# A change to a kernel

A Trainium2 kernel in raw Bass. Each change is traced through the code before it is run; then its result is given, and at the end why.

## The inputs

From the reference program:

~~~python
kernel_name = 'mk_audio_tower_d2_tok_audfeat256_r4_ff097e'
~~~

The reference program's inputs, by name, type and shape:

~~~text
x: float32 [16, 4, 256]
L0_tok_W1: float32 [64, 4]
L0_tok_b1: float32 [64]
L0_tok_W2: float32 [64, 64]
L0_tok_b2: float32 [64]
L0_tok_W3: float32 [64, 4]
L0_tok_b3: float32 [64]
L0_tok_W4: float32 [64, 64]
L0_tok_b4: float32 [64]
L0_attn_Wq: float32 [64, 64]
L0_attn_Wk: float32 [64, 64]
L0_attn_Wv: float32 [64, 64]
L0_attn_w_mlp: float32 [32]
L0_attn_b_mlp: float32 [1]
L0_ffn_router_w: float32 [8, 64]
L0_ffn_w1: float32 [8, 64, 64]
L0_ffn_b1: float32 [8, 64]
L0_ffn_w2: float32 [8, 64, 64]
L0_ffn_b2: float32 [8, 64]
L1_attn_time_w: float32 [512]
L1_attn_time_mix_k: float32 [1, 1, 64]
L1_attn_time_mix_v: float32 [1, 1, 64]
L1_attn_time_mix_r: float32 [1, 1, 64]
L1_attn_Wk: float32 [64, 64]
L1_attn_Wv: float32 [64, 64]
L1_attn_Wr: float32 [64, 64]
L1_attn_Wo: float32 [64, 64]
L1_ffn_W_gat: float32 [64, 16]
L1_ffn_att_src: float32 [4, 4]
L1_ffn_att_dst: float32 [4, 4]
L1_ffn_b_gat: float32 [16]
L1_ffn_ln_gamma: float32 [16]
L1_ffn_ln_beta: float32 [16]
L1_ffn_W1: float32 [4, 64, 128]
L1_ffn_b1: float32 [4, 128]
L1_ffn_W2: float32 [4, 128, 64]
L1_ffn_b2: float32 [4, 64]
L1_ffn_edge_index: int32 [2, 262144]
~~~

## The kernel

This version passes the check below. Parts that the changes do not touch are left out, as marked.

~~~python
import concourse.bass as bass
from concourse import mybir
from contextlib import ExitStack
P = 128
def audio_tower(nc, t):
    f32 = mybir.dt.float32
    ALU = mybir.AluOpType
    ACT = mybir.ActivationFunctionType
    AX = mybir.AxisListType
    ds = bass.ds
    NB, L, D = 8, 256, 64
    COLS = NB * L
    CH = 512
    NCH = COLS // CH
    TILES = COLS // P
    STEPS = 8
    G = 2
    NG = 2 * G
    QT = 32
    TPP = L // QT
    NR = 16
    E = 8
    EPS = 1e-5
    BIG = 1e30
    E1, HEADS = 4, 4
    f16, i32 = mybir.dt.float16, mybir.dt.int32
    NE = 262144
    EPP = NE // P
    GEN = EPP
    M = 4096
    NQ = M // P
    COUNT_IN = 16
    HT = 32
    XC = 104
    XT = 2 * XC
    RC = 16
    WL = 192
    GR, GS = 4, 56
    QG = NQ // GR
    ARENA = 34200
    K_MAX, K_SUM = 26, 20
    ctx = ExitStack()
    with ctx:
        def sb(name, shape, dt=f32):
            return ctx.enter_context(nc.sbuf_tensor(name, shape, dt))
        def sem(name):
            return ctx.enter_context(nc.semaphore(name))
        ps = ctx.enter_context(nc.psum_tensor("ps", [P, 8, CH], f32))
        arena = sb("arena", [P, ARENA])
        off = [0]
        def carve(shape, dt=f32):
            n = 1
            for d in shape:
                n *= d
            words = n * (2 if dt == f16 else 4) // 4
            a = arena[:, off[0]:off[0] + words]
            off[0] += words
            assert off[0] <= ARENA, off[0]
            a = a if dt == f32 else a.bitcast(dt)
            names = "abcd"[:len(shape)]
            if len(shape) > 1:
                a = a.rearrange("p (%s) -> p %s" % (" ".join(names), " ".join(names)), **dict(zip(names, shape)))
            return a
        h, dev, sq, nrm = [carve([COLS]) for _ in range(4)]
        x_sb = carve([COLS])[0:8]
        wt_sb = sb("wt_sb", [8, 2 * P])
        w_sb = sb("w_sb", [P, t["wmat"].shape[1]])
        c_sb = sb("c_sb", [P, t["cols"].shape[1]])
        slide = sb("slide", [P, 60])
        eye = sb("eye", [P, P])
        dyn = sb("dyn", [P, 8])
        rstd_t = sb("rstd_t", [P, 2 * TILES])
        a_sb = carve([COLS])
        up = carve([2, NB, L + 2])
        dn = carve([2, NB, L + 2])
        AFTER_TOK = [off[0]]
        q_sb = a_sb
        k_sb = dn[:, :, :, :].rearrange("p a b l -> p (a b l)")[:, 0:COLS]
        nq_sb, nk_sb = dev, sq
        v_sb = carve([TILES, P])
        relu = carve([NR, L])
        sc = sb("sc", [P, 2, L])
        st = sb("st", [P, 2, 4])
        vp = sb("vp", [P, 2, P])
        pT = sb("pT", [P, 2, 2, P])
        ao = sb("ao", [P, P])
        router = sb("router", [P, 16])
        moe_w = sb("moe_w", [P, 2, E, P])
        moe_b2 = sb("moe_b2", [16, P])
        pick = sb("pick", [16, E, P])
        rank_w = sb("rank_w", [P, E])
        lg, eq, s1, l2, s2 = [carve([2 * TILES, E]) for _ in range(5)]
        m1, mr = sb("m1", [P, 2 * TILES]), sb("mr", [P, 2 * TILES])
        cmbF = carve([COLS])[0:16]
        gbuf = carve([2, CH])
        gs = carve([2, CH])
        rk_raw = sb("rk_raw", [P, 3, P])
# ... lines 98 to 105 left out
        rw = carve([2, 2, L])
        off[0] = 4 * COLS
        hg, num, gtmp = [carve([NQ, 16]) for _ in range(3)]
        a_self, a_dst, a_top, a_y, den, e_self, e_alias, aliased = [carve([NQ, HEADS]) for _ in range(8)]
# ... lines 110 to 113 left out
        GATH_AT = [off[0]]
# ... lines 115 to 117 left out
        pn = carve([GR, QG, GS])
        T1_AT = [off[0]]
        t1 = carve([HEADS, QG, GS])
        t2 = carve([4, QG, GS])
# ... lines 122 to 127 left out
        outY = carve([TILES, 2, D])
        c_mask = arena[:, GATH_AT[0]:GATH_AT[0] + NQ * P].rearrange("p (q e) -> p q e", q=NQ)
        assert GATH_AT[0] + NQ * P <= T1_AT[0]
        c_pick = arena[:, COLS:COLS + NQ * P].rearrange("p (q e) -> p q e", q=NQ)
        c_diag = outY.rearrange("p t h f -> p (t h f)")[:, 0:6 * P].rearrange("p (r e) -> p r e", r=6)
        c_rhs = outY.rearrange("p t h f -> p (t h f)")[:, 6 * P:6 * P + NQ * 20].rearrange("p (q v) -> p q v", q=NQ)
        c_hot = outY.rearrange("p t h f -> p (t h f)")[:, 6 * P + NQ * 20:7 * P + NQ * 20]
        d_lo, d_hi = sb("d_lo", [P, EPP], f16), sb("d_hi", [P, EPP], f16)
        iota_x = sb("iota_x", [P, 64, HT], f16)[:, :, :]
        off[0] = COLS
        hot_lo = [carve([64, HT], f16) for _ in range(2)]
        hot_hi = [carve([64, HT], f16) for _ in range(2)]
        assert off[0] <= 3 * COLS
        off[0] = COLS
        e_src, e_dst, e_lo = [carve([EPP], i32) for _ in range(3)]
        assert off[0] <= 4 * COLS
        e_key = a_sb
        off[0] = AFTER_TOK[0]
        e_q, e_tmp = carve([EPP], i32), carve([EPP])
        off[0] = AFTER_TOK[0]
        hot = carve([XT, P], f16)
        off[0] = COLS
        slot_hot = [carve([2, WL], f16) for _ in range(4)]
        x_key = carve([XT])
# ... lines 152 to 157 left out
        hot_off = carve([XT // RC, P], f16)
        assert off[0] <= 4 * COLS
        w_gat = sb("w_gat", [P, 32])
        grow = sb("grow", [P, 5, 16])
# ... lines 162 to 166 left out
        table = nc.dram_tensor("gat_table", (M, 16), f32, kind="Internal").ap()
        q1f = sb("q1f", [P, GR * GS])
        table2 = nc.dram_tensor("gat_dst_table", (M, 8), f32, kind="Internal").ap()
# ... lines 170 to 189 left out
        hsb = sb("hsb", [64, 2, 64])
        nd = sb("nd", [P, NQ])
        s_key = sb("s_key", [P, GR, GS])
        s_idx = sb("s_idx", [P, GR * GS], i32)
        bad = sb("bad", [P, 4])
        W = {n: w_sb[:, i * P:(i + 1) * P] for i, n in enumerate(
            ["tok2", "tok4", "q", "k", "v", "mean"])}
        C = {n: c_sb[:, i:i + 1] for i, n in enumerate(["b1", "b2", "b3", "b4", "b_mlp", "mixk", "mixv", "mixr"] + ["moe_b1_%d" % e for e in range(E)])}
        s_w = sem("weights_loaded")
        s_c = sem("edge_constants_loaded")
        s_x = sem("x_loaded")
        dve_done = sem("dve_done")
        recip_done = sem("recip_done")
        vp_ready = sem("vp_ready")
        bias_ready, tok_a, tok_mm, tok_sum, tok_relu, tok_out_mm, h_tok = [sem(n) for n in (
            "bias_ready", "tok_a", "tok_mm", "tok_sum", "tok_relu", "tok_out_mm", "h_tok")]
        ln_mean, ln_dev, ln_sq, ln_var, ln_std, ln_rstd, ln_spread, ln_out = [
            sem("ln_" + n) for n in ("mean", "dev", "sq", "var", "std", "rstd", "spread", "out")]
        qk_mm, qk_copied, v_mm, v_copied = sem("qk_mm"), sem("qk_copied"), sem("v_mm"), sem("v_copied")
        relu_dve, relu_act, relu_used = sem("relu_dve"), sem("relu_act"), sem("relu_used")
        score_mm, score_read, max_ready, exp_ready, prob_ready = [sem(n) for n in (
            "score_mm", "score_read", "max_ready", "exp_ready", "prob_ready")]
        prob_T, pT_copied, pv_mm, ao_copied, ao_T, h_attn = [sem(n) for n in (
            "prob_T", "pT_copied", "pv_mm", "ao_copied", "ao_T", "h_attn")]
        lg_mm, ex_in, ex_done, cmb_ready, cmb_T, cmb_copied = [sem(n) for n in (
            "lg_mm", "ex_in", "ex_done", "cmb_ready", "cmb_T", "cmb_copied")]
        moe_hid, moe_bc, moe_gelu, moe_scaled, moe_used, moe_acc, h_moe = [sem(n) for n in (
            "moe_hid", "moe_bc", "moe_gelu", "moe_scaled", "moe_used", "moe_acc", "h_moe")]
        rk_scaled, rk_mm, rk_clip, rk_exp, rk_kv, rk_sums, rk_r, rk_sig, rk_gated, rk_y, h_rwkv = [sem(n) for n in (
            "rk_scaled", "rk_mm", "rk_clip", "rk_exp", "rk_kv", "rk_sums", "rk_r", "rk_sig", "rk_gated", "rk_y", "h_rwkv")]
        s_w2 = sem("late_weights_loaded")
        s_w3 = sem("last_weights_loaded")
        flag_in, flag_all, flag_ready, dve_tail, dve_live, gs_in, gs_out = [sem(n) for n in (
            "flag_in", "flag_all", "flag_ready", "dve_tail", "dve_live", "gs_in", "gs_out")]
        c_loaded, c_keyed, c_gathered, c_diagonal, c_rows, c_chain, c_tabled, c_table_written = [sem(n) for n in (
            "c_loaded", "c_keyed", "c_gathered", "c_diagonal", "c_rows", "c_chain", "c_tabled", "c_table_written")]
        c_free, c_paced, c_finished = sem("c_free"), sem("c_paced"), sem("c_finished")
        c_exp_in, c_exp_out, c_operands, c_summed = [sem(n) for n in ("c_exp_in", "c_exp_out", "c_operands", "c_summed")]
        gathered = [sem("gathered%d" % g) for g in range(GR)]
        gat_mm, hg_ready, hc_loaded, table_written, ge_in, ge_out, f_hid, f_gelu, f_out, f_copied, ones_ready = [sem(n) for n in (
            "gat_mm", "hg_ready", "hc_loaded", "table_written", "ge_in", "ge_out", "f_hid", "f_gelu", "f_out", "f_copied", "ones_ready")]
        outT_mm, outT_copied, s_out = sem("outT_mm"), sem("outT_copied"), sem("s_out")
        block = ctx.enter_context(nc.Block())
        out_v = t["out"].rearrange("(h b) l f -> h (b l) f", h=2).rearrange("h (t p) f -> p t h f", p=P)
        def ch(x, c):
            return x[:, c * CH:(c + 1) * CH]
        def seqs(x, k, c, off):
            return x[:, k, 2 * c:2 * c + 2, off:off + L]
        def seq_ps(b):
            return ps[:, b, :].rearrange("p (b l) -> p b l", b=2)
        LN_IN = [(h_tok, lambda c: c + 1), (h_attn, lambda c: 4 * (c + 1)), (h_moe, lambda c: c + 1),
                 (h_rwkv, lambda c: 2 * (c + 1))]
        def normed(k, c):
            return seqs(up, 0, c, 1) if k == 2 else ch(nrm, c)
        def cols2(x, k):
            return x.rearrange("p (b l) -> p b l", b=2) if k == 2 else x
        ON_ACT = [int(e % 5 in (1, 3)) for e in range(QT)]
        N_ACT = sum(ON_ACT)
        N_DVE = QT - N_ACT
        BEFORE = [sum(ON_ACT[:e]) for e in range(QT)]
        def query(e):
            return 8 * (e % 4) + e // 4
        def relu_free(eng, T, e):
            if isinstance(T, int):
                if T * QT + e - NR + 1 > 0:
                    eng.wait_ge(relu_used, T * QT + e - NR + 1)
            else:
                eng.wait_ge(relu_used, T * QT + (e - NR + 1))
        def wait(eng, s, v):
            if not isinstance(v, int) or v > 0:
                eng.wait_ge(s, v)
        e_loaded, e_digits, e_hot, e_hot_used, e_count, e_hsb, e_nd, e_nd_mm = [sem(n) for n in (
            "e_loaded", "e_digits", "e_hot", "e_hot_used", "e_count", "e_hsb", "e_nd", "e_nd_mm")]
        x_hot, x_count, x_cnt, x_off, x_slot, x_slot_used, x_routed, e_iota, e_done = [sem(n) for n in (
            "x_hot", "x_count", "x_cnt", "x_off", "x_slot", "x_slot_used", "x_routed", "e_iota", "e_done")]
        def live_edges_by_column(dve):
            ts, tt, stt = nc.vector.tensor_scalar, nc.vector.tensor_tensor, nc.vector.scalar_tensor_tensor
            att_s = grow[:, 0, :]
            PER = [K_MAX, K_SUM]
            base = [0, GEN * K_MAX + 8]
            def chained(pas, t_):
                n = [0]
                def link(ins):
                    n[0] += 1
                    ins.then_inc(c_chain, 1)
                    dve.wait_ge(c_chain, t_ * PER[pas] + (base[pas] + n[0]))
                return link, n
# ... lines 277 to 289 left out
            def source_scores(link, out_):
                link(tt(c_t[:, :], c_g[:, :], att_s, ALU.mult))
                link(nc.vector.reduce_sum(out_, c_t[:, :].rearrange("p (h e) -> p h e", h=HEADS), AX.X))
            nc.vector.memset(c_f[:, 3:4], 0.0).then_inc(c_free, 1)
            with dve.Fori(0, GEN) as t_:
                link, n = chained(0, t_)
                decode(link, 0, t_)
# ... lines 297 to 308 left out
                for hd in range(HEADS):
                    row = ps[:, hd // 3, (hd % 3) * P:(hd % 3 + 1) * P]
                    link(tt(c_pick, c_mask, row.unsqueeze(1).to_broadcast([P, NQ, P]), ALU.add))
                    link(nc.vector.reduce_max(c_top[:, :], c_pick, AX.X))
                    link(tt(a_top[:, :, hd], a_top[:, :, hd], c_top[:, :], ALU.max))
                assert n[0] == K_MAX, n[0]
            n = [GEN * K_MAX]
            def link(ins):
                n[0] += 1
                ins.then_inc(c_chain, 1)
                dve.wait_ge(c_chain, n[0])
            link(tt(a_y, a_top, a_dst, ALU.add))
            link(stt(a_top.rearrange("p q h -> p (q h)"), a_y.rearrange("p q h -> p (q h)"), 0.2,
                     a_y.rearrange("p q h -> p (q h)"), ALU.mult, ALU.max))
            link(nc.vector.memset(num, 0.0))
            link(nc.vector.memset(den, 0.0))
# ... lines 325 to 328 left out
            nc.vector.memset(c_row[:, 1, :], 0.0).then_inc(c_tabled, 1)
            with dve.Fori(0, GEN) as t_:
                link, n = chained(1, t_)
                decode(link, 1, t_)
# ... lines 333 to 335 left out
                link(tt(e4, e4, c_d[:, 0:4], ALU.add))
                link(stt(e4, e4, 0.2, e4, ALU.mult, ALU.max))
                link(tt(e4, e4, c_d[:, 4:8], ALU.subtract))
                ts(e4, e4, 0.0, None, ALU.min).then_inc(c_exp_in, 1)
# ... lines 340 to 346 left out
                for j in range(2):
# ... lines 348 to 350 left out
                    link(tt(num[:, qs, :], num[:, qs, :], part[:, :, 4:20], ALU.add))
                assert n[0] == K_SUM, n[0]
            nc.vector.memset(c_f[:, 3:4], 0.0).then_inc(c_finished, 1)
        def attend_and_mix(dve, link):
            ts, tt, stt = nc.vector.tensor_scalar, nc.vector.tensor_tensor, nc.vector.scalar_tensor_tensor
            att_s, att_d, b_gat, gamma, beta = [grow[:, j, :] for j in range(5)]
            def nodes(x):
                return x.unsqueeze(1).to_broadcast([P, NQ, 16])
            def q4(x):
                return x.rearrange("p q (h e) -> p q h e", h=HEADS)
            def flat(x, s_="p q f -> p (q f)"):
                return x.rearrange(s_)
# ... lines 363 to 388 left out
            def link_live(ins):
                nl[0] += 1
                ins.then_inc(dve_live, 1)
                dve.wait_ge(dve_live, nl[0])
            with dve.If(over < 1):
                for g in range(GR):
                    G_ = gath[:, g * GS:(g + 1) * GS, :]
                    S_ = g_src[:, g * GS:(g + 1) * GS, :]
# ... lines 397 to 407 left out
                    def over_w(x):
                        return x[:, qs, :].rearrange("p q h -> p h q").unsqueeze(3).to_broadcast([P, HEADS, QG, GS])
# ... lines 410 to 422 left out
            def link_tail(ins):
                nt[0] += 1
                ins.then_inc(dve_tail, 1)
                dve.wait_ge(dve_tail, nt[0])
# ... lines 427 to 457 left out
            def over_e1(x):
                return x.unsqueeze(2).to_broadcast([P, NQ, E1])
# ... lines 460 to 462 left out
            def first1(x, largest, pick_out):
                link_tail(tt(te, x, over_e1(largest), ALU.is_equal))
                link_tail(tt(te, te, ranks1, ALU.mult))
                link_tail(nc.vector.reduce_max(tmr, te, AX.X))
                link_tail(tt(pick_out, te, over_e1(tmr), ALU.is_equal))
# ... lines 468 to 485 left out
        def edges_dve(dve, link):
# ... lines 487 to 502 left out
            for c in range(2):
                part = e_key[:, c * EPP // 2:(c + 1) * EPP // 2]
                for j in range(XC // 8):
                    k8 = x_key[:, c * XC + 8 * j:c * XC + 8 * j + 8]
                    link(nc.vector.max(k8, part))
                    link(nc.vector.match_replace(part, k8, part, 0.0))
            link(nc.vector.reduce_max(bad[:, 0:1], e_key, AX.X))
# ... lines 510 to 523 left out
            for c in range(2):
# ... lines 525 to 527 left out
                link(tt(x_new[:, a:b_], x_new[:, a:b_], idxXT[:, a:b_], ALU.mult))
                link(nc.vector.tensor_tensor_scan(x_run[:, a:b_], x_zero[:, a:b_], x_new[:, a:b_], 0.0, ALU.max, ALU.max))
            link(tt(x_rank, idxXT[:, :], x_run, ALU.subtract))
            dve.wait_ge(x_count, 1)
# ... lines 532 to 542 left out
            for t_ in range(XT):
                if t_ >= 4:
                    dve.wait_ge(x_slot_used, t_ - 3)
                for j, x in enumerate((x_A, x_B)):
                    ins = ts(slot_hot[t_ % 4][:, j, :], idxW[:, :], x_rank[:, t_:t_ + 1], x[:, t_:t_ + 1], ALU.is_equal, ALU.mult)
                ins.then_inc(x_slot, 1)
# ... lines 549 to 551 left out
            for g in range(GR):
# ... lines 553 to 555 left out
                for j in range(GS // 8):
                    k8 = s_key[:, g, 8 * j:8 * j + 8]
                    link(nc.vector.max(k8, l_g))
                    link(nc.vector.match_replace(l_g, k8, l_g, 0.0))
                link(nc.vector.reduce_max(bad[:, 2 + (g > 0):3 + (g > 0)], l_g, AX.X))
                if g:
                    link(tt(bad[:, 2:3], bad[:, 2:3], bad[:, 3:4], ALU.max))
            link(ts(flag[:, 0:1], bad[:, 1:2], -float(WL), None, ALU.add))
            link(tt(flag[:, 0:1], flag[:, 0:1], bad[:, 0:1], ALU.max))
            tt(flag[:, 0:1], flag[:, 0:1], bad[:, 2:3], ALU.max).then_inc(flag_in, 1)
            dve.wait_ge(flag_all, 1)
            link(ts(flag[:, 1:2], flag[:, 1:2], 0.0, 1.0, ALU.max, ALU.min))
            nc.vector.tensor_copy(flag_i[:, :], flag[0:1, 1:2]).then_inc(flag_ready, 1)
            flat = s_key[:, :, :].rearrange("p g s -> p (g s)")
# ... lines 570 to 574 left out
        STEPS_C = (EPP // HT - COUNT_1) // COUNT_IN
        def alias_hots(dve, n):
            if n >= 2:
                dve.wait_ge(e_hot_used, n - 1)
            for dst, d in ((hot_lo[n % 2], d_lo), (hot_hi[n % 2], d_hi)):
                ins = nc.vector.tensor_tensor(dst, d[:, n * HT:(n + 1) * HT].unsqueeze(1).to_broadcast([P, 64, HT]),
                                              iota_x, ALU.is_equal)
            ins.then_inc(e_hot, 1)
        def count_aliases(pe, m):
            pe.wait_ge(e_hot, m + 1)
            for j in range(HT):
                ins = nc.tensor.matmul(ps[0:64, 6, 0:64], hot_lo[m % 2][:, :, j], hot_hi[m % 2][:, :, j],
                                       start=(m in (0, COUNT_1) and j == 0),
                                       stop=(m in (COUNT_1 - 1, EPP // HT - 1) and j == HT - 1))
            ins.then_inc(e_hot_used, 1)
        def edges_places(pe):
# ... lines 591 to 599 left out
            LOW, ONES = cst[:, 1, :], cst[:, 2, :]
            mm(ps[:, 6, 0:P], LOW, cnt_sb[:, 0, :], start=True, stop=True)
            mm(ps[:, 7, 0:P], ONES, cnt_sb[:, 0, :], start=True, stop=False)
            mm(ps[:, 7, 0:P], LOW, cnt_sb[:, 1, :], start=False, stop=True)
            mm(ps[:, 4, 0:P], ONES, cnt_sb[:, 0, :], start=True, stop=False)
            mm(ps[:, 4, 0:P], ONES, cnt_sb[:, 1, :], start=False, stop=True).then_inc(x_off, 1)
        def edges_routes(pe):
            mm = nc.tensor.matmul
            for t_ in range(XT):
                pe.wait_ge(x_slot, t_ + 1)
                ins = mm(ps[:, 5, 0:2 * WL], hot[:, t_, :], slot_hot[t_ % 4].rearrange("p a b -> p (a b)"),
                         start=(t_ == 0), stop=(t_ == XT - 1))
                ins.then_inc(x_slot_used, 1)
            pe.wait_ge(x_slot_used, XT)
            mm(ps[0:32, 4, 256:257], eye[:, 0:32], eye[:, 0:1], start=True, stop=True).then_inc(x_routed, 1)
        def load_column(act, pas, t_):
            act.wait_ge(c_free, t_ + (pas * GEN + 1))
            for dst, k in ((c_src, 0), (c_dst, 1)):
                act.dma_start(dst[:, :], edge_cols[k][:, ds(t_, 1)], allow_slow_non_contiguous=True).then_inc(c_loaded, 16)
        edge_cols = t["edges"].rearrange("a (p k) -> a p k", p=P)
        def gather_live(pool):
            for w_ in range(GR * GS):
                nc.gpsimd.indirect_dma_start(gath[:, w_, :], None, table,
                                                 bass.IndirectOffsetOnAxis(ap=s_idx[:, w_:w_ + 1], axis=0)).then_inc(gathered[w_ // GS], 16)
        @block.gpsimd
        def _(pool):
            nc.gpsimd.iota(idx128[:, :], [[1, P]], base=0, channel_multiplier=0, allow_small_or_imprecise_dtypes=True).then_inc(e_iota, 1)
            nc.gpsimd.iota(idxW[:, :], [[1, WL]], base=0, channel_multiplier=0, allow_small_or_imprecise_dtypes=True).then_inc(e_iota, 1)
            nc.gpsimd.iota(idxXT[:, :], [[1, XT]], base=0, channel_multiplier=0, allow_small_or_imprecise_dtypes=True).then_inc(e_iota, 1)
            nc.gpsimd.iota(iota_x, [[1, 64], [0, HT]], base=0, channel_multiplier=0, allow_small_or_imprecise_dtypes=True).then_inc(e_iota, 1)
            nc.gpsimd.memset(c_w[:, :], 0.0).then_inc(c_paced, 1)
            nc.gpsimd.iota(lane_id[:, :], [[1, 1]], base=0, channel_multiplier=1, allow_small_or_imprecise_dtypes=True).then_inc(e_iota, 1)
            nc.gpsimd.iota(idxQ[:, :], [[1, NQ]], base=0, channel_multiplier=0, allow_small_or_imprecise_dtypes=True).then_inc(e_iota, 1)
            pool.wait_ge(flag_in, 1)
            nc.gpsimd.partition_all_reduce(flag[:, 1:2], flag[:, 0:1], P, bass.bass_isa.ReduceOp.max).then_inc(flag_all, 1)
            pool.wait_ge(e_done, 1)
            pool.wait_ge(flag_ready, 1)
            pool.wait_ge(table_written, 16)
            over = pool.value_load(flag_i[0:1, 0:1], min_val=0, max_val=1)
            with pool.If(over < 1):
                gather_live(pool)
            with pool.Else():
                with pool.Fori(0, GEN) as t_:
                    pool.wait_ge(c_paced, t_ + 1)
                    pool.wait_ge(c_keyed, t_ + 1)
                    nc.gpsimd.tensor_tensor(c_w[:, 1:2], c_w[:, 0:1], c_w[:, 0:1], ALU.add).then_inc(c_paced, 1)
                    nc.gpsimd.indirect_dma_start(c_g[:, :], None, table,
                                                 bass.IndirectOffsetOnAxis(ap=c_si[:, 0:1], axis=0)).then_inc(c_gathered, 16)
                pool.wait_ge(c_table_written, 16)
                with pool.Fori(0, GEN) as t_:
                    pool.wait_ge(c_paced, t_ + (GEN + 1))
                    pool.wait_ge(c_keyed, t_ + (GEN + 1))
                    nc.gpsimd.tensor_tensor(c_w[:, 1:2], c_w[:, 0:1], c_w[:, 0:1], ALU.add).then_inc(c_paced, 1)
                    nc.gpsimd.indirect_dma_start(c_g[:, :], None, table,
                                                 bass.IndirectOffsetOnAxis(ap=c_si[:, 0:1], axis=0)).then_inc(c_gathered, 16)
                    nc.gpsimd.indirect_dma_start(c_d[:, :], None, table2,
                                                 bass.IndirectOffsetOnAxis(ap=c_di[:, 0:1], axis=0)).then_inc(c_gathered, 16)
        @block.sync
        def _(sp):
            edge = t["edges"].rearrange("a (p k) -> a p k", p=P)
            sp.dma_start(c_sb[:, :], t["cols"]).then_inc(s_w, 16)
            sp.dma_start(slide[:, :], t["slide"]).then_inc(s_w, 16)
            sp.dma_start(x_sb[:, :], t["x"]).then_inc(s_x, 16)
            sp.dma_start(wt_sb[:, :], t["wtok"]).then_inc(s_x, 16)
# ... lines 664 to 686 left out
            over = sp.value_load(flag_i[0:1, 0:1], min_val=0, max_val=1)
            with sp.If(over < 1):
                sp.nop()
            with sp.Else():
                sp.wait_ge(c_tabled, 1)
                sp.dma_start(table2.rearrange("(q p) f -> p q f", p=P), c_tab[:, :, :]).then_inc(c_table_written, 16)
# ... lines 693 to 697 left out
        def _(dve):
            n = [0]
            def link(ins):
                n[0] += 1
                ins.then_inc(dve_done, 1)
                dve.wait_ge(dve_done, n[0])
# ... lines 704 to 716 left out
            def layernorm(k):
                for c in range(NCH):
                    dve.wait_ge(ln_mean, NCH * k + c + 1)
                    nc.vector.tensor_tensor(ch(dev, c), ch(h, c), ps[:, c, :], ALU.subtract).then_inc(ln_dev, 1)
                dve.wait_ge(ln_std, k + 1)
                nc.vector.reciprocal(rstd_t[:, :], rstd_t[:, :]).then_inc(ln_rstd, 1)
                for c in range(NCH):
                    dve.wait_ge(ln_spread, NCH * k + c + 1)
                    nc.vector.tensor_tensor(normed(k, c), cols2(ch(dev, c), k), cols2(ps[:, 4 + c, :], k), ALU.mult).then_inc(ln_out, 1)
            layernorm(0)
            for j in range(4):
                dve.wait_ge(v_mm, j + 1)
                nc.vector.tensor_copy(v_sb[:, 4 * j:4 * j + 4, :],
                                      ps[:, 4 + j, :].rearrange("p (t f) -> p t f", t=4)).then_inc(v_copied, 1)
            dve.wait_ge(qk_copied, 16)
            def softmax_max(T, par):
                dve.wait_ge(relu_used, T * QT + QT)
                nc.vector.tensor_scalar(sc[:, par, :], ps[:, par, 0:L], C["b_mlp"], 0.0,
                                        ALU.add, ALU.max).then_inc(score_read, 1)
                dve.wait_ge(score_read, T + 1)
                nc.vector.reduce_max(st[:, par, 0:1], sc[:, par, :], AX.X, negate=True).then_inc(max_ready, 1)
            def softmax_scale(T, par):
                dve.wait_ge(exp_ready, T + 1)
                nc.vector.reciprocal(st[:, par, 2:3], st[:, par, 1:2]).then_inc(recip_done, 1)
                dve.wait_ge(recip_done, T + 1)
                nc.vector.tensor_scalar(sc[:, par, :], sc[:, par, :], st[:, par, 2:3], None,
                                        ALU.mult).then_inc(prob_ready, 1)
            def add_out(u):
                dve.wait_ge(ao_T, u + 1)
                hs = h[:, ds(u * P, P)]
                nc.vector.tensor_tensor(hs, hs, ps[:, 5, 0:P], ALU.add).then_inc(h_attn, 1)
            def pair_of_batches(pair, first):
                for k in range(TPP):
                    T = pair * TPP + k
                    last = not (first and k == 0)
                    for e in range(QT):
                        if not ON_ACT[e]:
                            relu_free(dve, T, e)
                            nc.vector.tensor_scalar(relu[:, e % NR, :], nk_sb[:, ds(pair * L, L)],
                                                    nq_sb[:, ds(pair * L + (k * QT + query(e)), 1)], 0.0,
                                                    ALU.subtract, ALU.max).then_inc(relu_dve, 1)
                        if e == 10 and last:
                            softmax_max(T - 1, (k + 1) % 2)
                        if e == 24 and last:
                            softmax_scale(T - 1, (k + 1) % 2)
                        if e == 6 and k % 4 == 3 and not (first and k == 3):
                            add_out(pair * 2 + (k // 4 - 1))
            pair_of_batches(0, True)
            with dve.Fori(1, NB) as pair:
                pair_of_batches(pair, False)
            softmax_max(NB * TPP - 1, 1)
            softmax_scale(NB * TPP - 1, 1)
            add_out(TILES - 1)
            layernorm(1)
            dve.wait_ge(s_w2, 9 * 16)
            NT = 2 * TILES
            def over_e(x):
                return x[:, :].unsqueeze(2).to_broadcast([P, NT, E])
# ... lines 775 to 779 left out
            def first_of_the_largest(x, largest, pick_out):
                link(nc.vector.tensor_tensor(eq[:, :, :], x[:, :, :], over_e(largest), ALU.is_equal))
                link(nc.vector.tensor_tensor(eq[:, :, :], eq[:, :, :], ranks, ALU.mult))
                link(nc.vector.reduce_max(mr[:, :], eq[:, :, :], AX.X))
                link(nc.vector.tensor_tensor(pick_out[:, :, :], eq[:, :, :], over_e(mr), ALU.is_equal))
# ... lines 785 to 815 left out
            def time_values(b):
                bank = ps[:, b % 4, :].rearrange("p (k w f) -> p k w f", k=2, w=2)
                dve.wait_ge(rk_mm, b + 1)
                wait(dve, rk_sums, b - 1)
                nc.vector.tensor_scalar(kT[:, b % 2, :, :], bank[:, :, 0, :], -60.0, 30.0,
                                        ALU.max, ALU.min).then_inc(rk_clip, 1)
                dve.wait_ge(rk_exp, b + 1)
                nc.vector.tensor_tensor(kvT[:, b % 2, :, :], kT[:, b % 2, :, :], bank[:, :, 1, :],
                                        ALU.mult).then_inc(rk_kv, 1)
            def gate(b):
                dve.wait_ge(rk_sums, b + 1)
                dve.wait_ge(rk_sig, b // 2 + 1)
                wait(dve, rk_y, b - 1)
                link(nc.vector.reciprocal(rw[:, b % 2, 0, :], ps[:, 4 + b % 2, 0:L]))
                link(nc.vector.tensor_tensor(rw[:, b % 2, 0, :], rw[:, b % 2, 0, :], ps[:, 4 + b % 2, L:2 * L], ALU.mult))
                nc.vector.tensor_tensor(rw[:, b % 2, 1, :], rw[:, b % 2, 0, :], sig[:, b * L:(b + 1) * L],
                                        ALU.mult).then_inc(rk_gated, 1)
            def add_y(b):
                dve.wait_ge(rk_y, b + 1)
                hs = h[:, b * L:(b + 1) * L]
                nc.vector.tensor_tensor(hs, hs, ps[:, 7, 0:L], ALU.add).then_inc(h_rwkv, 1)
            for b in range(NB + 2):
                if b < NB:
                    time_values(b)
                if 1 <= b <= NB:
                    gate(b - 1)
                if b >= 2:
# ... lines 843 to 845 left out
        def copy_y(act, n):
            hh, c, e = n // (NCH * E1), n // E1 % NCH, n % E1
            act.wait_ge(f_out, n + 1)
            y = yb.rearrange("p (t h e) f -> p t h e f", h=2, e=E1)[:, 4 * c:4 * c + 4, hh, e, :]
            act.activation(y, ps[:, 2 + n % 2, 0:4 * D].rearrange("p (t f) -> p t f", t=4), ACT.Copy).then_inc(f_copied, 1)
        @block.scalar
        def _(act):
# ... lines 853 to 857 left out
            for s in range(1, STEPS):
                for c in range(NCH):
                    for d, x in enumerate((up, dn)):
                        act.wait_ge(tok_mm, (s - 1) * 8 + 2 * c + d + 1)
                        act.activation(seqs(x, s % 2, c, 1), seq_ps((2 * c + d) % 4), ACT.Relu, bias=dyn[:, 0:1]).then_inc(tok_relu, 1)
# ... lines 863 to 865 left out
            def layernorm(k):
                for c in range(NCH):
                    act.wait_ge(ln_dev, NCH * k + c + 1)
                    act.activation(ch(sq, c), ch(dev, c), ACT.Square).then_inc(ln_sq, 1)
                act.wait_ge(ln_var, k + 1)
                act.activation(rstd_t[:, :], ps[:, 4, 0:2 * TILES], ACT.Sqrt, bias=dyn[:, 3:4]).then_inc(ln_std, 1)
            layernorm(0)
            for c in range(NCH):
                for d, (x, nx) in enumerate(((q_sb, nq_sb), (k_sb, nk_sb))):
                    act.wait_ge(qk_mm, 2 * c + d + 1)
                    act.activation(ch(x, c), ps[:, (2 * c + d) % 4, :], ACT.Copy).then_inc(qk_copied, 1)
                    act.activation(ch(nx, c), ps[:, (2 * c + d) % 4, :], ACT.Copy, scale=-1.0).then_inc(qk_copied, 1)
            act.wait_ge(qk_copied, 16)
            act.wait_ge(v_copied, 4)
            def softmax_exp(T, par):
                act.wait_ge(max_ready, T + 1)
                act.activation(sc[:, par, :], sc[:, par, :], ACT.Exp, bias=st[:, par, 0:1],
                               accum_out=st[:, par, 1:2]).then_inc(exp_ready, 1)
            def copy_pT(T, par):
                act.wait_ge(prob_T, T + 1)
                act.activation(pT[:, par, :, :].rearrange("p k j -> p (k j)"), ps[:, 4, 0:2 * P],
                               ACT.Copy).then_inc(pT_copied, 1)
            def copy_ao(u):
                act.wait_ge(pv_mm, 4 * u + 4)
                act.activation(ao[:, :], ps[:, 6, 0:P], ACT.Copy).then_inc(ao_copied, 1)
            def pair_of_batches(pair, first):
                for k in range(TPP):
                    T = pair * TPP + k
                    for e in range(QT):
                        if ON_ACT[e]:
                            relu_free(act, T, e)
                            act.activation(relu[:, e % NR, :], k_sb[:, ds(pair * L, L)], ACT.Relu,
                                           bias=q_sb[:, ds(pair * L + (k * QT + query(e)), 1)],
                                           scale=-1.0).then_inc(relu_act, 1)
                        if e == 4 and not (first and k < 2):
                            copy_pT(T - 2, k % 2)
                        if e == 12 and k % 4 == 2 and not (first and k == 2):
                            copy_ao(pair * 2 + (k // 4 - 1))
                        if e == 14 and k == 2:
                            wait(act, pv_mm, pair * TPP)
                            act.activation(vp[:, :, :], v_sb[:, ds(pair * 2, 2), :], ACT.Copy).then_inc(vp_ready, 1)
                        if e == 16 and not (first and k == 0):
                            softmax_exp(T - 1, (k + 1) % 2)
            pair_of_batches(0, True)
            with act.Fori(1, NB) as pair:
                pair_of_batches(pair, False)
            T = NB * TPP
            copy_pT(T - 2, 0)
# ... lines 914 to 927 left out
            for c in range(NCH):
                act.wait_ge(rk_r, c + 1)
                act.activation(ch(sig, c), ps[:, 6, :], ACT.Sigmoid).then_inc(rk_sig, 1)
            for b in range(NB):
                act.wait_ge(rk_clip, b + 1)
                act.activation(kT[:, b % 2, :, :], kT[:, b % 2, :, :], ACT.Exp).then_inc(rk_exp, 1)
# ... lines 934 to 947 left out
            over = act.value_load(flag_i[0:1, 0:1], min_val=0, max_val=1)
            with act.If(over < 1):
                for g in range(GR):
                    act.wait_ge(ge_in, g + 1)
                    act.activation(t1, t1, ACT.Exp).then_inc(ge_out, 1)
            with act.Else():
                with act.Fori(0, GEN) as t_:
                    load_column(act, 0, t_)
                with act.Fori(0, GEN) as t_:
                    load_column(act, 1, t_)
                    act.wait_ge(c_exp_in, t_ + 1)
# ... lines 959 to 966 left out
        def _(pe):
# ... lines 968 to 972 left out
            for s in range(1, STEPS):
                for c in range(NCH):
                    for d, x in enumerate((up, dn)):
                        i = (s - 1) * 8 + 2 * c + d
                        b = i % 4
                        pe.wait_ge(tok_relu, i + 5 if i >= 4 else 2 * i + 2)
                        mm(ps[:, b, :], wt_sb[:, 0:P], ch(x_sb, c), start=True, stop=False)
                        mm(seq_ps(b), W["tok2"], seqs(x, (s - 1) % 2, c, 2 * d), start=False, stop=True).then_inc(tok_mm, 1)
                if s == STEPS - 3:
                    pe.wait_ge(s_c, 48)
                    edges_places(pe)
            pe.wait_ge(tok_relu, STEPS * 8)
            for c in range(NCH):
                o = ps[:, c, :].rearrange("p (b l) -> p b l", b=2)
                mm(ps[:, c, :], wt_sb[:, P:2 * P], ch(x_sb, c), start=True, stop=False)
                mm(o, W["tok4"], seqs(up, (STEPS - 1) % 2, c, 0), start=False, stop=False)
                mm(o, W["tok4"], seqs(dn, (STEPS - 1) % 2, c, 2), start=False, stop=True).then_inc(tok_out_mm, 1)
            edges_routes(pe)
            pe.wait_ge(e_done, 1)
# ... lines 992 to 1006 left out
            layernorm(0)
            for c in range(NCH):
                pe.wait_ge(ln_out, c + 1)
                for d, w in enumerate(("q", "k")):
                    n = 2 * c + d
                    if n >= 4:
                        pe.wait_ge(qk_copied, 2 * (n - 4) + 2)
                    mm(ps[:, n % 4, :], W[w], ch(nrm, c), start=True, stop=True).then_inc(qk_mm, 1)
            for j in range(4):
                for i in range(4):
                    ins = mm(ps[:, 4 + j, i * P:(i + 1) * P], nrm[:, (4 * j + i) * P:(4 * j + i + 1) * P], W["v"],
                             start=True, stop=True)
                ins.then_inc(v_mm, 1)
            pe.wait_ge(qk_copied, 16)
            pe.wait_ge(v_copied, 4)
            def scores(T, pair, k):
                wait(pe, score_read, T - 1)
                nd, na = 0, 0
                for e in range(QT):
                    if ON_ACT[e]:
                        na += 1
                        pe.wait_ge(relu_act, T * N_ACT + na)
                    else:
                        nd += 1
                        pe.wait_ge(relu_dve, T * N_DVE + nd)
                    j, r = e % 4, e // 4
                    ins = mm(ps[32 * j:32 * j + 32, k % 2, 0:L], slide[:, 28 - 4 * r:60 - 4 * r],
                             relu[:, e % NR, :], start=(r == 0), stop=(r == 7))
                    ins.then_inc(relu_used, 1)
            def transposes(T, par):
                wait(pe, prob_ready, T + 1)
                wait(pe, pT_copied, T)
                for kb in range(2):
                    ins = nc.tensor.transpose(ps[:, 4, kb * P:(kb + 1) * P], sc[:, par, kb * P:(kb + 1) * P], eye[:, :])
                ins.then_inc(prob_T, 1)
            def values(T, pair, k):
                pe.wait_ge(pT_copied, T + 1)
                if k == 0:
                    pe.wait_ge(vp_ready, pair + 1)
                if k % 4 == 0:
                    wait(pe, ao_copied, T // 4 if isinstance(T, int) else pair * 2 + k // 4)
                s = k % 4
                for g in range(NG):
# ... lines 1050 to 1055 left out
            def out_T(u):
                pe.wait_ge(ao_copied, u + 1)
                wait(pe, h_attn, u)
                nc.tensor.transpose(ps[:, 5, 0:P], ao[:, :], eye[:, :]).then_inc(ao_T, 1)
            def pair_of_batches(pair, first):
                for k in range(TPP):
                    T = pair * TPP + k
                    scores(T, pair, k)
                    if not (first and k == 0):
                        transposes(T - 1, (k + 1) % 2)
                    if not (first and k < 2):
                        values(T - 2, pair if k >= 2 else pair - 1, (k - 2) % TPP)
                    if k % 4 == 2 and not (first and k == 2):
                        out_T(pair * 2 + (k // 4 - 1))
            pair_of_batches(0, True)
            with pe.Fori(1, NB) as pair:
                pair_of_batches(pair, False)
            T = NB * TPP
            transposes(T - 1, 1)
            values(T - 2, NB - 1, TPP - 2)
            values(T - 1, NB - 1, TPP - 1)
            out_T(TILES - 1)
            layernorm(1)
# ... lines 1079 to 1089 left out
            def expert_out(m):
                c, e = m // E, m % E
                pe.wait_ge(moe_scaled, m + 1)
                if e == 0:
                    wait(pe, h_moe, c - 1)
                mm(ps[:, 4 + c % 2, :], moe_w[:, 1, e, :], gs[:, m % 2, :], start=(e == 0), stop=False).then_inc(moe_used, 1)
                if e == E - 1:
                    mm(ps[:, 4 + c % 2, :], moe_b2[:, :], ch(cmbF, c), start=False, stop=True).then_inc(moe_acc, 1)
            pe.wait_ge(cmb_copied, NCH)
            for m in range(NCH * E):
# ... lines 1100 to 1113 left out
            def keys_values(b):
                wait(pe, rk_kv, b - 3)
                for kb in range(2):
                    for prev in range(2):
                        o = 1 - prev + kb * P
                        ins = mm(ps[:, b % 4, kb * 2 * P:(kb + 1) * 2 * P], up[:, 0, b, o:o + P],
                                 rk_w[:, prev, 0:2, :].rearrange("p w f -> p (w f)"), start=(prev == 0), stop=(prev == 1))
                ins.then_inc(rk_mm, 1)
            def receptance(c):
                wait(pe, rk_sig, c)
                for prev in range(2):
                    ins = mm(seq_ps(6), rk_w[:, prev, 2, :], seqs(up, 0, c, 1 - prev), start=(prev == 0), stop=(prev == 1))
                ins.then_inc(rk_r, 1)
            def sums(b):
                pe.wait_ge(rk_kv, b + 1)
                wait(pe, rk_gated, b - 1)
                for j, (x, w) in enumerate(((kT, tri), (kvT, tw))):
                    for kb in range(2):
                        ins = mm(ps[:, 4 + b % 2, j * L:(j + 1) * L], x[:, b % 2, kb, :], w[:, kb, :],
                                 start=(kb == 0), stop=(kb == 1))
                ins.then_inc(rk_sums, 1)
            def project(b):
                pe.wait_ge(rk_gated, b + 1)
                wait(pe, h_rwkv, b)
                mm(ps[:, 7, 0:L], wo_sb[:, :], rw[:, b % 2, 1, :], start=True, stop=True).then_inc(rk_y, 1)
            for c in range(NCH):
                receptance(c)
            for b in range(NB + 2):
                if b < NB:
                    keys_values(b)
                if 1 <= b <= NB:
                    sums(b - 1)
                if b >= 2:
# ... lines 1147 to 1154 left out
            def expert(n):
                e = n % E1
                wait(pe, f_copied, n - 1)
                mm(ps[:, 2 + n % 2, 0:4 * D].rearrange("p (t f) -> p t f", t=4), ones1[:, :],
                   b2r[:, e, :].unsqueeze(1).to_broadcast([1, 4, D]), start=True, stop=False)
                pe.wait_ge(f_gelu, n + 1)
                for j in range(4):
                    ins = mm(ps[:, 2 + n % 2, j * D:(j + 1) * D], g1[:, n % 2, j * P:(j + 1) * P], w2s[:, e, :],
                             start=False, stop=(j == 3))
                ins.then_inc(f_out, 1)
# ... lines 1165 to 1187 left out
            with pe.Else():
# ... lines 1189 to 1200 left out
                pe.wait_ge(c_finished, 1)
            pe.wait_ge(h_rwkv, NB)
            for i in range(TILES):
                nc.tensor.transpose(ps[:, i // 4, (i % 4) * P:(i % 4 + 1) * P], h[:, i * P:(i + 1) * P],
                                    eye[:, :]).then_inc(outT_mm, 1)
_OUTS = [((16, 256, 64), "float32")]
def kernel(**inputs):
# ... lines 1208 to 1213 left out
    def diag(w):
        a, b = w.shape
        o = np.zeros((2 * a, 2 * b), f32)
        o[:a, :b] = w
        o[a:, b:] = w
        return o
    def twice(v):
        return np.concatenate([v, v]).reshape(128, 1)
# ... lines 1222 to 1240 left out
    arrays["rank_w"] = np.tile(np.arange(8, 0, -1).astype(f32), (128, 1))
# ... lines 1242 to 1248 left out
    slide = np.zeros((128, 60), f32)
# ... lines 1250 to 1256 left out
    arrays["grow"] = np.tile(np.concatenate(rows), (128, 1))
# ... lines 1258 to 1268 left out
    t = {k: nc.dram_tensor("in_" + k, a.shape, _mybir.dt.from_np(a.dtype), kind="ExternalInput").ap() for k, a in arrays.items()}
    for n, (shape, dtype) in enumerate(_OUTS):
        t["out"] = nc.dram_tensor("out_0", shape, _mybir.dt.from_np(np.dtype(dtype)), kind="ExternalOutput").ap()
# ... lines 1272 to 1275 left out
~~~

## The check

Each version is built for the chip and then run in the instruction-level simulator with its race detector on. The run must end, and the outputs must be finite and agree with the reference within bounds. A version can fail by a data race, a semaphore race, a deadlock, NaN or inf, wrong values, a read of memory that it has not written, or a refusal by the build. The simulator fills memory that was never written with NaN and refuses most reads of bytes that still belong to an earlier tile.

## Change 1, to the kernel above

~~~diff
--- before.py
+++ after.py
@@ -19,6 +19,7 @@
     QT = 32
     TPP = L // QT
     NR = 16
+    N_POOL = 6
     E = 8
     EPS = 1e-5
     BIG = 1e30
@@ -69,6 +70,10 @@
         slide = sb("slide", [P, 60])
         eye = sb("eye", [P, P])
         dyn = sb("dyn", [P, 8])
+        pool_kq = sb("pool_kq", [P, 2, L])
+        g_paced = sem("g_paced")
+        bias_q = sb("bias_q", [P, NB * TPP])
+        g_w = sb("g_w", [P, 2])
         rstd_t = sb("rstd_t", [P, 2 * TILES])
         a_sb = carve([COLS])
         up = carve([2, NB, L + 2])
@@ -79,6 +84,7 @@
         nq_sb, nk_sb = dev, sq
         v_sb = carve([TILES, P])
         relu = carve([NR, L])
+        maxes = arena[:, off[0]:off[0] + 2 * N_POOL * L].rearrange("p (t n l) -> p t n l", t=2, n=N_POOL)
         sc = sb("sc", [P, 2, L])
         st = sb("st", [P, 2, 4])
         vp = sb("vp", [P, 2, P])
@@ -207,6 +213,7 @@
             sem("ln_" + n) for n in ("mean", "dev", "sq", "var", "std", "rstd", "spread", "out")]
         qk_mm, qk_copied, v_mm, v_copied = sem("qk_mm"), sem("qk_copied"), sem("v_mm"), sem("v_copied")
         relu_dve, relu_act, relu_used = sem("relu_dve"), sem("relu_act"), sem("relu_used")
+        max_pool, bias_q_mm, kq_copied = sem("max_pool"), sem("bias_q_mm"), sem("kq_copied")
         score_mm, score_read, max_ready, exp_ready, prob_ready = [sem(n) for n in (
             "score_mm", "score_read", "max_ready", "exp_ready", "prob_ready")]
         prob_T, pT_copied, pv_mm, ao_copied, ao_T, h_attn = [sem(n) for n in (
@@ -243,10 +250,10 @@
             return seqs(up, 0, c, 1) if k == 2 else ch(nrm, c)
         def cols2(x, k):
             return x.rearrange("p (b l) -> p b l", b=2) if k == 2 else x
-        ON_ACT = [int(e % 5 in (1, 3)) for e in range(QT)]
-        N_ACT = sum(ON_ACT)
-        N_DVE = QT - N_ACT
-        BEFORE = [sum(ON_ACT[:e]) for e in range(QT)]
+        MAKER = "VAVGAVAVGVAVAGVAVAGVAVAGVVAVAGVV"
+        ON_POOL = [e for e in range(QT) if MAKER[e] == "G"]
+        N_ACT, N_DVE = MAKER.count("A"), MAKER.count("V")
+        assert len(MAKER) == QT and {e % 4 for e in ON_POOL} == set(range(4))
         def query(e):
             return 8 * (e % 4) + e // 4
         def relu_free(eng, T, e):
@@ -632,6 +639,31 @@
             nc.gpsimd.iota(idxQ[:, :], [[1, NQ]], base=0, channel_multiplier=0, allow_small_or_imprecise_dtypes=True).then_inc(e_iota, 1)
             pool.wait_ge(flag_in, 1)
             nc.gpsimd.partition_all_reduce(flag[:, 1:2], flag[:, 0:1], P, bass.bass_isa.ReduceOp.max).then_inc(flag_all, 1)
+            nc.gpsimd.memset(g_w[:, :], 0.0).then_inc(g_paced, 1)
+            pool.wait_ge(qk_copied, 16)
+            def pace(number):
+                pool.wait_ge(g_paced, number)
+                nc.gpsimd.tensor_tensor(g_w[:, 1:2], g_w[:, 0:1], g_w[:, 0:1], ALU.add).then_inc(g_paced, 1)
+            def pair_of_batches(pair, first):
+                done = 0 if first else pair * (TPP + 2) - 2
+                if not first:
+                    pool.wait_ge(max_pool, pair * (TPP * N_POOL))
+                    pace(done)
+                for j, x in enumerate((nk_sb, nq_sb)):
+                    nc.gpsimd.tensor_copy(pool_kq[:, j, :], x[:, ds(pair * L, L)]).then_inc(kq_copied, 1)
+                pool.wait_ge(kq_copied, pair * 2 + 2)
+                pace(done + 1)
+                for k in range(TPP):
+                    T = pair * TPP + k
+                    if not (first and k < 2):
+                        pool.wait_ge(relu_used, T * QT - QT)
+                        pace(done + 2 + (k - 2 if first else k))
+                    for m, e in enumerate(ON_POOL):
+                        nc.gpsimd.tensor_scalar(maxes[:, k % 2, m, :], pool_kq[:, 0, :],
+                                                pool_kq[:, 1, k * QT + query(e):k * QT + query(e) + 1], None, ALU.max).then_inc(max_pool, 1)
+            pair_of_batches(0, True)
+            with pool.Fori(1, NB) as pair:
+                pair_of_batches(pair, False)
             pool.wait_ge(e_done, 1)
             pool.wait_ge(flag_ready, 1)
             pool.wait_ge(table_written, 16)
@@ -729,9 +761,11 @@
                 nc.vector.tensor_copy(v_sb[:, 4 * j:4 * j + 4, :],
                                       ps[:, 4 + j, :].rearrange("p (t f) -> p t f", t=4)).then_inc(v_copied, 1)
             dve.wait_ge(qk_copied, 16)
+            dve.wait_ge(bias_q_mm, 1)
+            link(nc.vector.tensor_scalar(bias_q[:, :], ps[:, 5, 0:NB * TPP], C["b_mlp"], None, ALU.add))
             def softmax_max(T, par):
                 dve.wait_ge(relu_used, T * QT + QT)
-                nc.vector.tensor_scalar(sc[:, par, :], ps[:, par, 0:L], C["b_mlp"], 0.0,
+                nc.vector.tensor_scalar(sc[:, par, :], ps[:, par, 0:L], bias_q[:, ds(T, 1)], 0.0,
                                         ALU.add, ALU.max).then_inc(score_read, 1)
                 dve.wait_ge(score_read, T + 1)
                 nc.vector.reduce_max(st[:, par, 0:1], sc[:, par, :], AX.X, negate=True).then_inc(max_ready, 1)
@@ -750,7 +784,7 @@
                     T = pair * TPP + k
                     last = not (first and k == 0)
                     for e in range(QT):
-                        if not ON_ACT[e]:
+                        if MAKER[e] == "V":
                             relu_free(dve, T, e)
                             nc.vector.tensor_scalar(relu[:, e % NR, :], nk_sb[:, ds(pair * L, L)],
                                                     nq_sb[:, ds(pair * L + (k * QT + query(e)), 1)], 0.0,
@@ -892,7 +926,7 @@
                 for k in range(TPP):
                     T = pair * TPP + k
                     for e in range(QT):
-                        if ON_ACT[e]:
+                        if MAKER[e] == "A":
                             relu_free(act, T, e)
                             act.activation(relu[:, e % NR, :], k_sb[:, ds(pair * L, L)], ACT.Relu,
                                            bias=q_sb[:, ds(pair * L + (k * QT + query(e)), 1)],
@@ -1019,19 +1053,26 @@
                 ins.then_inc(v_mm, 1)
             pe.wait_ge(qk_copied, 16)
             pe.wait_ge(v_copied, 4)
+            for e in ON_POOL:
+                j, r = e % 4, e // 4
+                own = [x for x in ON_POOL if x % 4 == j]
+                ins = mm(ps[32 * j:32 * j + 32, 5, 0:NB * TPP], slide[:, 28 - 4 * r:60 - 4 * r], q_sb[:, query(e)::QT],
+                         start=(e == own[0]), stop=(e == own[-1]))
+            ins.then_inc(bias_q_mm, 1)
             def scores(T, pair, k):
                 wait(pe, score_read, T - 1)
-                nd, na = 0, 0
                 for e in range(QT):
-                    if ON_ACT[e]:
-                        na += 1
-                        pe.wait_ge(relu_act, T * N_ACT + na)
+                    tile = relu[:, e % NR, :]
+                    if MAKER[e] == "A":
+                        pe.wait_ge(relu_act, T * N_ACT + MAKER[:e + 1].count("A"))
+                    elif MAKER[e] == "V":
+                        pe.wait_ge(relu_dve, T * N_DVE + MAKER[:e + 1].count("V"))
                     else:
-                        nd += 1
-                        pe.wait_ge(relu_dve, T * N_DVE + nd)
+                        pe.wait_ge(max_pool, T * N_POOL + MAKER[:e + 1].count("G"))
+                        tile = maxes[:, k % 2, ON_POOL.index(e), :]
                     j, r = e % 4, e // 4
                     ins = mm(ps[32 * j:32 * j + 32, k % 2, 0:L], slide[:, 28 - 4 * r:60 - 4 * r],
-                             relu[:, e % NR, :], start=(r == 0), stop=(r == 7))
+                             tile, start=(r == 0), stop=(r == 7))
                     ins.then_inc(relu_used, 1)
             def transposes(T, par):
                 wait(pe, prob_ready, T + 1)
~~~

### Trace

**Step 1. Hunks in order.**
- `N_POOL = 6`.
- New tensors `pool_kq` [P,2,256], `bias_q` [P,64], `g_w` [P,2]; semaphore `g_paced`.
- `maxes`: arena view at `off[0]` after `relu`, 2·6·256 = 3072 words; `off` does not advance.
- Semaphores `max_pool`, `bias_q_mm`, `kq_copied`.
- `MAKER` replaces `ON_ACT`; `BEFORE` is removed.
- GpSimd loop: copies `nk_sb`, `nq_sb` into `pool_kq`, writes `maxes`.
- VectorE: `bias_q` from PSUM bank 5; `softmax_max` uses `bias_q[:, ds(T, 1)]`.
- VectorE and ScalarE pick queries by `MAKER`.
- TensorE: bias matmuls into bank 5; `scores` reads `maxes` for "G".

**Step 2. MAKER.** G stands at e = 3, 8, 13, 18, 23, 29: six, equal to `N_POOL`; residues 3,0,1,2,3,1 cover 0..3, so the assert holds. A stands at 1,4,6,10,12,15,17,20,22,26,28 (11); V counts 15; 6+11+15 = 32. No printed line uses `BEFORE` or `ON_ACT` after the change.

**Step 3. Arithmetic.** VectorE writes max(nk − nq, 0) = max(q − k, 0). GpSimd writes max(−k, −q), and max(−k, −q) + q = max(q − k, 0). The missing term is slide·q. The bias matmul uses the same `slide[:, 28 - 4 * r:60 - 4 * r]` and quadrant j, with `q_sb[:, query(e)::QT]`: column 32T + query(e), 64 columns. In `scores` the column is pair·256 + 32k + query(e) = 32T + query(e). For e = 29, query = 15, last column 2031 < 2048. The indices match, and the terms add before the outer `ALU.max` with 0.

**Step 4. Accumulation in bank 5.** Quadrant 3: e = 3 starts, e = 23 stops. Quadrant 1: 13 starts, 29 stops. Quadrants 0 and 2: one matmul each. The Trainium skill ("PSUM — Partial Sum Buffer") states that groups in different quadrants of one bank are independent, and warns about two groups in one quadrant; each quadrant here holds one group. All 128 partitions × 64 columns are written before the read.

**Step 5. Who else touches bank 5?** The V copy reads `ps[:, 4 + j, :]`; TensorE waits `v_copied` ≥ 4 before the bias matmuls. VectorE reads after `bias_q_mm` ≥ 1; the increment sits on the last matmul, and the Trainium skill ("TensorE: Matmul & The Clock Gate") states that matmuls end in program order. The next write is `out_T(0)` at k = 6, after `scores(2)` waited `score_read` ≥ 1, which VectorE raises only after `link` waited for the `bias_q` instruction. That `link` also orders `bias_q` before its use as a scalar. The counter `n` in `link` is static and the call lies outside the `Fori`.

**Step 6. Where does `maxes` lie?** h, dev, sq, nrm, x_sb, a_sb take 6·2048 = 12288 words; up and dn 4128 each, ending at 20544; `v_sb` ends at 22592; `relu` at 26688. `maxes` is 26688..29760, inside 34200. It overlaps lg..s2 (to 27968) and `cmbF` (to 30016), used by the MoE stage after `layernorm(1)`. VectorE reaches that stage after `softmax_max(63)` waited `relu_used` ≥ 2048, so all reads are done, and those reads waited `max_pool` ≥ 384.

Backwards: `hot` runs from 20544 for 208·128/2 = 13312 words to 33856, covering `maxes`. `edges_routes` reads it and waits `x_slot_used` ≥ XT before the q/k matmuls; GpSimd waits `qk_copied` ≥ 16, downstream of those. `e_q`, `e_tmp` end at 24640, below `maxes`. The graph tensors `pn`, `t1`, `outY` have offsets and timing partly left out; `v_sb` and `relu` occupy the adjacent range from the same point of the schedule.

**Step 7. Does GpSimd block something needed earlier?** The new loop precedes `pool.wait_ge(e_done, 1)` and the gather. The question is whether q/k or attention needs `gathered`. TensorE waits `e_done` before `layernorm(0)`; `e_done` comes from no printed GpSimd line. ScalarE's `ge_in` wait and TensorE's `If` branch come after the RWKV stage. The call site of `attend_and_mix` is left out; its Exp partner on ScalarE sits after attention. `flag_all` is raised before the new waits. No printed cycle.

**Step 8. `g_paced` by hand.** The memset gives 1. Pair 0: done = 0; `pace(1)` waits 1, gives 2; k = 2 waits 2, gives 3; k = 7 waits 7, gives 8. Pair 1: done = 10 − 2 = 8; `pace(8)` gives 9, `pace(9)` gives 10, k = 0..7 wait 10..17, ending at 18 = done for pair 2. Pair 7: done 68, ending 78. Every wait names exactly the current count, and each increment issues only after the previous one arrived, so no wait is met by a different increment.

**Step 9. `pool_kq`.** Write then read: copies raise `kq_copied`; the wait is pair·2+2 (2, 4, 16). Read then overwrite: pair p waits `max_pool` ≥ 48p, which is every GpSimd instruction of earlier pairs (48 for pair 1, 336 for pair 7). The sources dev and sq were written before `qk_copied` reached 16, and are next written in `layernorm(1)`, after TensorE consumed the last `maxes`.

**Step 10. `maxes` double buffer.** Slot k % 2 equals T % 2 since TPP = 8. Writing T needs `scores(T-2)` finished: `relu_used` ≥ (T−1)·32 = `T * QT - QT`. T = 2 waits 32; T = 8 waits 224; T = 63 waits 1984. T = 0, 1 write fresh slots. TensorE waits T·6 + count: T = 0, e = 3 waits 1; T = 63, e = 29 waits 384, the total. A partial count such as 1 relies on the six writes completing in order; each covers all eight cores, each core in order, so instruction m completes before m+1. No cycle: GpSimd at T needs only TensorE at T−2.

**Step 11. The `relu` ring.** Matmuls for G still increment `relu_used`, so the count stays 32 per T. Slot e % 16 is freed by global matmul T·32+e−16, waited as +1. When that matmul was a G (e = 19 against 3), the wait is stricter than needed and the last real reader, 32 back, is covered. `relu_dve` waits T·15 + count, `relu_act` T·11 + count. Interleaved softmax calls keep their e positions, outside the `MAKER` test.

**Step 12. Legality and space.** GpSimd operands are all SBUF, with static offsets for the scalar; the copy uses a register slice. The strided moving operand steps 32 elements along the partition. New SBUF is 2048 + 256 + 8 = 2312 bytes per partition; the total cannot be formed, as tensors are left out. Printed semaphores number about 125 plus four, under the 256 on the core, of which some are reserved. The Trainium skill ("SBUF — State Buffer") states that the port shared by VectorE and GpSimd blocks for one instruction: a delay only.

**Step 13. Weighing.** No printed line yields a fault. The riskiest new access is GpSimd's overwrite of `maxes`, closed by `pool.wait_ge(relu_used, T * QT - QT)`; its overlap with `hot` closes through `qk_copied`. Residual risks are a build limit on space or registers in the new `Fori`, then left-out arena users. The forecast is a pass.

Verdict before the run: it passes the check (chance of passing: 72 in 100).

### Result

The version passed the check.

## Why change 1 passed

A near version failed with a data race:

~~~text
RaceCondition: Single-core race (core 0)
WRITE(pool_kq) without proper synchronization with prior op READ(pool_kq) which is Pool instruction #73, but this WRITE is only synchronized with Pool instructions through #60.
Prior Instruction I-133 :  PL TensorScalarPtr out=[dt.float32@arena_set+29504:[[34200, 128], [1, 256]]] in=[dt.float32@pool_kq_set:[[512, 128], [1, 256]], dt.float32@pool_kq_set+495:[[512, 128], [1, 1]]] op0=AluOpType.max reverse0=False op1=AluOpType.bypass reverse1=False apply_transpose=False is_tensor_scalar_addr=False is_scalar_tensor_tensor=False is_tensor_tensor_scan=False negate_second_output=False  update:S[max_pool]++1
[cut]
~~~

From that version to this one:

~~~diff
--- before.py
+++ after.py
@@ -646,14 +646,17 @@
                 nc.gpsimd.tensor_tensor(g_w[:, 1:2], g_w[:, 0:1], g_w[:, 0:1], ALU.add).then_inc(g_paced, 1)
             def pair_of_batches(pair, first):
+                done = 0 if first else pair * (TPP + 2) - 2
+                if not first:
+                    pool.wait_ge(max_pool, pair * (TPP * N_POOL))
+                    pace(done)
                 for j, x in enumerate((nk_sb, nq_sb)):
                     nc.gpsimd.tensor_copy(pool_kq[:, j, :], x[:, ds(pair * L, L)]).then_inc(kq_copied, 1)
-                done = 1 if first else pair * (TPP + 1) - 1
                 pool.wait_ge(kq_copied, pair * 2 + 2)
-                pace(done)
+                pace(done + 1)
                 for k in range(TPP):
                     T = pair * TPP + k
                     if not (first and k < 2):
                         pool.wait_ge(relu_used, T * QT - QT)
-                        pace(done + 1 + (k - 2 if first else k))
+                        pace(done + 2 + (k - 2 if first else k))
                     for m, e in enumerate(ON_POOL):
                         nc.gpsimd.tensor_scalar(maxes[:, k % 2, m, :], pool_kq[:, 0, :],
~~~

The place most exposed is `pool_kq`. It has no slot per pair, so the copies for pair p overwrite what the 48 `tensor_scalar` instructions of pair p−1 read. The line `pool.wait_ge(max_pool, pair * (TPP * N_POOL))` holds those copies until all earlier max instructions have completed: 48 for pair 1, 336 for pair 7.

The near version lacks that wait, and its `tensor_copy` into `pool_kq` follows the last max with only queue order between them. The message names a write of `pool_kq` against a prior read by an instruction whose scalar lies at offset 495 = 256 + 239, where 239 = 7·32 + `query(29)`. The prior output at 29504 = 26688 + (6 + 5)·256 is slot 1, m = 5: the last max of a pair, k = 7. The two `tensor_copy` instructions are the only writers of `pool_kq`, so the write is a copy that opens the next pair.

The deciding rule comes from the message: a Pool write must be synchronized with earlier Pool reads of the same bytes. Reader and writer here both start at partition 0. Whether the near version does harm on a chip was not run and is not settled. The `pace` numbers shift by one per pair because `pace(done)` was added; whether the wait suffices without it is not run.

The trace in hindsight. Step 9 decided it: it named the overwrite of `pool_kq` and the wait of 48 per pair (336 for pair 7). Step 13 ranked `maxes` as riskiest, while the near version broke on `pool_kq`. The message confirms the base 26688 of step 6. Step 6 rested on left-out offsets of `pn`, `t1`, `outY`, step 7 on the left-out call of `attend_and_mix`, and step 12 on an unformed space total and an approximate semaphore count (the printed ones number 122 before the four new ones). The pass settles, for the build and the simulator only, space, registers in the new `Fori`, the arena overlaps, and the partial `max_pool` counts of step 10.

To carry over. When a GpSimd loop refills a single staging buffer each trip, check for a wait on the completion count of the previous trip's GpSimd readers before the refill. The race detector does not accept queue order on that engine in its place.
